# A change to a kernel

A Trainium2 kernel in raw Bass. Each change is traced through the code before it is run; then its result is given, and at the end why.

## The inputs

From the reference program:

~~~python
kernel_name = 'mk_seq_postln_d1_jaxref_r8_b17c87'
_drawn_inputs = setup_inputs
def setup_inputs(seed: int=0):
    np.random.seed(seed)
    _w = jnp.asarray
    def _L0_attn_setup():
        import jax, jax.numpy as jnp
        import numpy as np
        B, N, D = (8, 128, 512)
        H = 8
        HEAD_DIM = D // H
        E = HEAD_DIM // H
        key = jax.random.key(seed)
        ks = jax.random.split(key, 7)
        s = 0.02
        return {'x': jax.random.normal(ks[0], (B, N, D), dtype=jnp.float32), 'Wqk_w': jax.random.normal(ks[1], (2 * HEAD_DIM, D), dtype=jnp.float32) * s, 'Wqk_b': jnp.zeros((2 * HEAD_DIM,), dtype=jnp.float32), 'Wv_w': jax.random.normal(ks[2], (HEAD_DIM, D), dtype=jnp.float32) * s, 'Wv_b': jnp.zeros((HEAD_DIM,), dtype=jnp.float32), 'Wo_w': jax.random.normal(ks[3], (D, HEAD_DIM), dtype=jnp.float32) * s, 'Wo_b': jnp.zeros((D,), dtype=jnp.float32)}
    _L0_attn_in = _L0_attn_setup()
    def _L0_ffn_setup():
        import jax, jax.numpy as jnp
        import numpy as np
        H = 512
        I = 1792
        G = 128
        def dequant(q, s, g=G):
            O, In = q.shape
            return (q.reshape(O, In // g, g).astype(s.dtype) * s[:, :, None]).reshape(O, In)
        key = jax.random.key(seed)
        ks = jax.random.split(key, 7)
        x = jax.random.normal(ks[0], (2, 256, H), dtype=jnp.float32)
        def mk_qlinear(kq, ksc, out_d, in_d):
            q = jax.random.randint(kq, (out_d, in_d), -8, 8, dtype=jnp.int32)
            s = jax.random.uniform(ksc, (out_d, in_d // G), dtype=jnp.float32, minval=0.005, maxval=0.02)
            return (q, s)
        gate_q, gate_s = mk_qlinear(ks[1], ks[2], I, H)
        up_q, up_s = mk_qlinear(ks[3], ks[4], I, H)
        down_q, down_s = mk_qlinear(ks[5], ks[6], H, I)
        return {'x': x, 'gate_q': gate_q, 'gate_s': gate_s, 'up_q': up_q, 'up_s': up_s, 'down_q': down_q, 'down_s': down_s}
    _L0_ffn_in = _L0_ffn_setup()
    _d = {'L0_attn_x': _L0_attn_in['x'], 'L0_attn_Wqk_w': _L0_attn_in['Wqk_w'], 'L0_attn_Wqk_b': _L0_attn_in['Wqk_b'], 'L0_attn_Wv_w': _L0_attn_in['Wv_w'], 'L0_attn_Wv_b': _L0_attn_in['Wv_b'], 'L0_attn_Wo_w': _L0_attn_in['Wo_w'], 'L0_attn_Wo_b': _L0_attn_in['Wo_b'], 'L0_ffn_gate_q': _L0_ffn_in['gate_q'], 'L0_ffn_gate_s': _L0_ffn_in['gate_s'], 'L0_ffn_up_q': _L0_ffn_in['up_q'], 'L0_ffn_up_s': _L0_ffn_in['up_s'], 'L0_ffn_down_q': _L0_ffn_in['down_q'], 'L0_ffn_down_s': _L0_ffn_in['down_s']}
    _x0 = _d['L0_attn_x']
    _d['L0_attn_x'] = jax.random.normal(jax.random.fold_in(jax.random.key(seed), 1), (2, 1024, 512), dtype=_x0.dtype)
    del _x0
    return _d
def setup_inputs(seed=0):
    import zlib
    import numpy as np
    out = dict(_drawn_inputs(seed))
    spreads = {'L0_attn_Wqk_b': (0.0, 0.8), 'L0_attn_Wv_b': (0.0, 0.8), 'L0_attn_Wo_b': (0.0, 0.1)}
    factors = {'L0_attn_Wqk_w': 8.0, 'L0_attn_Wv_w': 8.0, 'L0_attn_Wo_w': 8.0}
    for name, (base, spread) in spreads.items():
        noise = np.random.default_rng([zlib.crc32(name.encode()), seed]).standard_normal(out[name].shape)
        drawn = base * np.exp(spread * noise) if base else spread * noise
        out[name] = jnp.asarray(drawn.astype(out[name].dtype))
    for name, factor in factors.items():
        out[name] = (out[name] * factor).astype(out[name].dtype)
    return out
~~~

## The kernel

This version passes the check below. Parts that the changes do not touch are left out, as marked.

~~~python
from contextlib import ExitStack
import numpy as np
import concourse.bass as bass
from concourse import mybir
ALU = mybir.AluOpType
ACT = mybir.ActivationFunctionType
F32 = mybir.dt.float32
F16 = mybir.dt.float16
BF16 = mybir.dt.bfloat16
I32 = mybir.dt.int32
AX = mybir.AxisListType
P = 128
B, N, D = 2, 1024, 512
T = B * N
H, E = 8, 8
HD = H * E
I = 1792
C = D // P
G = I // P
TB = 512
NB = T // TB
BT = TB // P
KT = N // P
SLOTS = 12
KR = SLOTS * E
MROW = 9 * E
VC = 32
HG = 4
NG = H // HG
STEPS = NG * KT
ALL = NB * STEPS
FG = HG * BT * 2
FIRST = NB * NG * FG
AHEAD = FG + 14
TILES = NB * G
LAG = 6
NM = LAG + 2
EPS = 1e-5
WSCALE = 1024.0
MINUS_ONES = float(np.array([0xBF80BF80], np.uint32).view(np.float32)[0])
def build(nc, x, xT, wqkT, bqk, wvT, bv, woT, gq, gs, uq, us, dq, ds, out):
    ctx = ExitStack()
    with ctx:
        def sb(name, shape, dt):
            return ctx.enter_context(nc.sbuf_tensor(name, shape, dt))
        def sem(name):
            return ctx.enter_context(nc.semaphore(name))
        stack = [sb(f"stack{b}", [P, 2, H * N], BF16) for b in range(B)]
        ks = [stack[b][0:KR, 0, :].rearrange("p (h n) -> p h n", h=H) for b in range(B)]
        qs = [stack[b][0:KR, 1, :].rearrange("p (k h n) -> p k h n", k=N // TB, h=H) for b in range(B)]
        wd = stack[0][:, :, 0:G * D].bitcast(F16).rearrange("p s (g n) -> p s g n", g=G)
        mparts = stack[1][:, 0, 0:2 * NM * TB].bitcast(F16).rearrange("p (s k n) -> p s k n", s=2, k=NM)
        yt = stack[1][:, 1, 0:2 * BT * TB].bitcast(F32).rearrange("p (t n) -> p t n", t=BT)
        arena = sb("arena", [P, NB, C * TB], F32)
# ... lines 55 to 96 left out
        ps = ctx.enter_context(nc.psum_tensor("ps", [P, 8, TB], F32))
        bank = [ps[:, k, :] for k in range(8)]
        AVB, GUB = 6, 4
        RING, TAIL_RING = (4, 5, 7), (0, 1, 2)
        ds_scaled = nc.dram_tensor("ds_scaled", [G, D], F32, kind="Internal").ap()
# ... lines 102 to 110 left out
        s_sds = sem("down_scales_multiplied")
        s_sdd = sem("down_scales_stored")
        s_dq = [sem(f"down_q_loaded{k}") for k in range(2)]
        s_dsb = [sem(f"down_scales_spread{k}") for k in range(2)]
        s_id = sem("identity_ready")
        s_fill = sem("stack_rows_filled")
        s_zero = sem("v_zeroed")
        s_const = sem("constants_set")
        s_proj = sem("projection_full")
        s_projr = sem("projection_read")
        s_vt = sem("v_transposed")
        s_vc = sem("v_placed")
        s_split = sem("qk_residual_ready")
        s_parts = sem("qk_parts_ready")
        s_stk = [sem(f"k_and_q_block0_stacked{b}") for b in range(B)]
        s_stp = sem("rest_of_k_stacked0")
        s_stq = [sem(f"q_block1_stacked{b}") for b in range(B)]
        s_rf = sem("ring_full")
        s_rr = {"dve": sem("ring_read_by_dve"), "act": sem("ring_read_by_act")}
        s_mxc = sem("maxima_combined")
        s_msp = sem("maxima_split")
        s_mrow = sem("max_parts_ready")
        s_mld = [sem(f"max_rows_in_stack{g}") for g in range(NG)]
        s_scf = sem("scores_full")
        s_exp = sem("exp_done")
        s_av = sem("av_step_done")
        s_ave = sem("av_evacuated")
        s_rec = sem("denominators_inverted")
        s_bn = sem("ln_stats_of_tile")
        s_st = sem("ln_mean_variance_ready")
        s_ve = sem("ln_variance_plus_eps")
        s_rstd = sem("ln_inverse_ready")
        s_x1 = sem("x1_ready")
        s_hi = sem("x1t_high_ready")
        s_lo = sem("x1t_low_ready")
# ... lines 146 to 155 left out
        s_mh = sem("inner_high_ready")
        s_ml = sem("inner_low_ready")
        s_dn = sem("down_tile_done")
        s_dnl = sem("down_last_bank_done")
        s_ye = sem("down_evacuated")
        s_y = sem("down_added")
        s_res = sem("result_ready")
        s_out = sem("output_stored")
        block = ctx.enter_context(nc.Block())
        def ring_at(n):
            first = [("first", AHEAD + 4 * n + j, 0) for j in range(4) if AHEAD + 4 * n + j < FIRST]
            other = []
            f, r = divmod(n + 3, KT)
            if r == 0 and f < NB * NG:
                other.append(("M", f, 0))
            f, r = divmod(n - 9, KT)
            if r == 0 and 0 <= f:
                other.append(("avT", f, 0))
            u, r = divmod(n - STEPS, STEPS)
            if 0 <= u < NB - 1:
                if r == 2:
# ... lines 177 to 179 left out
                if r in X1T_AT:
                    other.append(("x1T", u, X1T_AT.index(r)))
            return first[0:2] + other + first[2:4]
        WO_AT, X1T_AT = (4, 6, 7, 8), (12, 13, 14, 15)
        before = [("first", n, 0) for n in range(AHEAD)]
        before.insert(FG + 5, ("M", 0, 0))
        tail = [("avT", NB * NG - 1, 0), ("attT", NB - 1, 0)] + [("wo", NB - 1, k) for k in range(BT)] \
            + [None, None, None] + [("x1T", NB - 1, c) for c in range(C)]
        def tail_at(t, half):
            i = 2 * t + half
            return [tail[i]] if i < len(tail) and tail[i] else []
        ring_order = before + [use for n in range(ALL) for use in ring_at(n)]
        BEFORE_TAIL = len(ring_order)
        ring_order = ring_order + [use for use in tail if use]
        ring_index = {use: i for i, use in enumerate(ring_order)}
        def ring_bank(*use):
            i = ring_index[use]
            return bank[RING[i % 3] if i < BEFORE_TAIL else TAIL_RING[i % 3]]
        def ring_count(*use):
            return ring_index[use] + 1
        def reader(use):
            return "act" if use[0] in ("attT", "x1T") else "dve"
        read_counts = []
        for i, use in enumerate(ring_order):
            read_counts.append(1 + sum(reader(other) == reader(use) for other in ring_order[:i]))
        def wait_read(engine, *use):
            engine.wait_ge(s_rr[reader(use)], read_counts[ring_index[use]])
        def wait_ring_read(engine, end):
            for name in ("dve", "act"):
                engine.wait_ge(s_rr[name], sum(reader(use) == name for use in ring_order[:end]))
        def k_slot(engine, b, i, j, done):
            r = (3 * i + j) * E
            engine.dma_start(ks[b][r:r + E, :, :], part[j][HD:2 * HD, :]).then_inc(done, 16)
        def q_slot(engine, b, i, j, block):
            r = (3 * i + j) * E
            engine.dma_start(qs[b][r:r + E, block, :, :], part[i][0:HD, block * TB:(block + 1) * TB])\
                  .then_inc((s_stk, s_stq)[block][b], 16)
        @block.sync
        def _(sp):
            def load_xt(b):
                for k in range(2):
                    if b == 0 and k == 0:
                        sp.dma_start(wqk_s[:], wqkT).then_inc(s_wqk, 16)
                    for c in range(C):
                        q0 = (2 * b + k) * TB
                        sp.dma_start(xt[k][:, c, :], xT[c, :, q0:q0 + TB]).then_inc(s_xt[k][c], 16)
                    if b == 0 and k == 0:
                        sp.dma_start(bqk_s[:], bqk).then_inc(s_bqk, 16)
            load_xt(0)
            sp.dma_start(wv_s[:], wvT).then_inc(s_wv, 16)
            sp.dma_start(bv_s[:], bv).then_inc(s_wv, 16)
            sp.wait_ge(s_fill, 2)
            for i in range(3):
                sp.wait_ge(s_parts, i + 1)
                for j in range(3):
                    q_slot(sp, 0, i, j, 0)
            for j in range(3):
                sp.wait_ge(s_parts, 3 + j + 1)
                k_slot(sp, 0, 0, j, s_stk[0])
            sp.wait_ge(s_proj, 3)
            load_xt(1)
            for i in range(3):
                for j in range(3):
                    q_slot(sp, 0, i, j, 1)
            sp.dma_start(wo_s[:], woT).then_inc(s_wo, 16)
            def max_rows(f):
                u, g = divmod(f, NG)
                sp.wait_ge(s_mrow, f + 1)
                sp.wait_ge(s_rf, ring_count("first", (f + 1) * FG - 1, 0))
                b, k = divmod(u, N // TB)
                for i in range(3):
                    dst = qs[b][MROW + i:MROW + i + 1, k, g * HG:(g + 1) * HG, :]
                    sp.dma_start(dst, mp[:, f % 2, i, :]).then_inc(s_mld[g], 16)
            max_rows(0)
            sp.dma_start(gs_s[:], gs).then_inc(s_sc, 16)
            sp.dma_start(us_s[:], us).then_inc(s_sc, 16)
            sp.dma_start(sdr[:], ds).then_inc(s_sdr, 16)
            max_rows(1)
            sp.dma_start(x1[:, 0:8, :], x[0:8].rearrange("t p n -> p t n")).then_inc(s_x[0], 16)
            max_rows(2)
            max_rows(3)
            sp.wait_ge(s_stk[1], 16 * 18)
            sp.wait_ge(s_stq[1], 16 * 9)
            sp.wait_ge(s_vt, B)
            sp.dma_start(x1[:, 8:16, :], x[8:16].rearrange("t p n -> p t n")).then_inc(s_x[1], 16)
            for f in range(4, NB * NG):
                max_rows(f)
            for blk in range(NB - 1):
                sp.wait_ge(s_res, BT * (blk + 1))
                sp.dma_start(out[blk * BT:(blk + 1) * BT].rearrange("t p n -> p t n"),
                             x1[:, blk * BT:(blk + 1) * BT, :]).then_inc(s_out, 16)
            for t in range(T // P - BT, T // P):
                sp.wait_ge(s_res, t + 1)
                sp.dma_start(out[t], x1[:, t, :]).then_inc(s_out, 16)
            sp.wait_ge(s_out, 16 * (NB - 1 + BT))
        @block.gpsimd
        def _(pool):
            nc.gpsimd.memset(ident[:], 0.0).then_inc(s_id, 1)
# ... lines 278 to 281 left out
            def fill(b):
                for k, value in enumerate((MINUS_ONES, 0.0)):
                    if 2 * b + k:
                        pool.wait_ge(s_fill, 2 * b + k)
                    nc.gpsimd.memset(stack[b][64:96, k, :].bitcast(F32), value).then_inc(s_fill, 1)
            fill(0)
            def inverse(n, tiles=slice(0, BT)):
                pool.wait_ge(s_st, n + 1)
                nc.gpsimd.tensor_scalar(veps[:, tiles], mv[:, tiles, 1], EPS, None, ALU.add).then_inc(s_ve, 1)
                pool.wait_ge(s_ve, n + 1)
                nc.gpsimd.tensor_tensor(rstd[:, tiles], veps[:, tiles], mhalf[:, tiles], ALU.pow).then_inc(s_rstd, 1)
            def load_down(g):
                if g >= 2:
                    pool.wait_ge(s_w32, g - 1)
                pool.dma_start(dqs[:, g % 2, :], dq[g]).then_inc(s_dq[g % 2], 16)
                pool.dma_start(dsb[:, g % 2, :], ds_scaled[g:g + 1, :].to_broadcast([P, D])).then_inc(s_dsb[g % 2], 16)
            def down_weights(g):
                if g + 1 < G:
                    load_down(g + 1)
                pool.wait_ge(s_dq[g % 2], 16 * (g // 2 + 1))
                pool.wait_ge(s_dsb[g % 2], 16 * (g // 2 + 1))
                if g:
                    pool.wait_ge(s_wl, g)
                else:
                    pool.wait_ge(s_fill, 4)
                nc.gpsimd.tensor_tensor(w32[:], dqs[:, g % 2, :], dsb[:, g % 2, :], ALU.mult).then_inc(s_w32, 1)
                if g == 0:
                    pool.wait_ge(s_scf, 2 * ALL // B)
                pool.wait_ge(s_w32, g + 1)
                nc.gpsimd.tensor_copy(wd[:, 0, g, :], w32[:]).then_inc(s_wh, 1)
                pool.wait_ge(s_wh, g + 1)
                nc.gpsimd.tensor_tensor(wd[:, 1, g, :], w32[:], wd[:, 0, g, :], ALU.subtract).then_inc(s_wl, 1)
                pool.wait_ge(s_wl, g + 1)
            for j in range(3):
                pool.wait_ge(s_parts, 3 + j + 1)
                for i in (1, 2):
                    k_slot(pool, 0, i, j, s_stp)
            pool.wait_ge(s_stk[0], 16 * 12)
            pool.wait_ge(s_stp, 16 * 6)
            for c in range(C):
                pool.dma_start(wg[:, c, :], gq[c]).then_inc(s_gu, 16)
                pool.dma_start(wu[:, c, :], uq[c]).then_inc(s_gu, 16)
            fill(1)
            pool.wait_ge(s_fill, 4)
            pool.wait_ge(s_projr, 5)
            pool.wait_ge(s_stq[0], 16 * 9)
            nc.gpsimd.tensor_copy(part[0], qkf).then_inc(s_parts, 1)
            pool.wait_ge(s_parts, 7)
            nc.gpsimd.tensor_tensor(res1, qkf, part[0], ALU.subtract).then_inc(s_split, 1)
            pool.wait_ge(s_split, 3)
            nc.gpsimd.tensor_copy(part[1], res1).then_inc(s_parts, 1)
            pool.wait_ge(s_parts, 8)
            nc.gpsimd.tensor_tensor(part[2], res1, part[1], ALU.subtract).then_inc(s_parts, 1)
            pool.wait_ge(s_parts, 9)
            for i in range(3):
                for j in range(3):
                    k_slot(pool, 1, i, j, s_stk[1])
                    q_slot(pool, 1, i, j, 0)
            for i in range(3):
                for j in range(3):
                    q_slot(pool, 1, i, j, 1)
            pool.wait_ge(s_sds, 1)
            pool.dma_start(ds_scaled, sdr[:]).then_inc(s_sdd, 16)
            pool.wait_ge(s_sdd, 16)
            def x1_low(u, c):
                pool.wait_ge(s_hi, u * C + c + 1)
                wait_read(pool, "x1T", u, c)
                nc.gpsimd.tensor_tensor(x1t[u][:, 1, c, :], x32[:, c, :], x1t[u][:, 0, c, :], ALU.subtract)\
                  .then_inc(s_lo, 1)
            inverse(0)
            load_down(0)
            for c in range(C):
                x1_low(0, c)
            for g in range(G):
                down_weights(g)
                if g == 3:
# ... lines 358 to 365 left out
            def inner_low(t):
                pool.wait_ge(s_mh, t + 1)
                if t:
                    pool.wait_ge(s_ml, t)
                if t >= NM:
                    pool.wait_ge(s_dn, t - NM + 1)
                nc.gpsimd.tensor_tensor(mparts[:, 1, t % NM, :], sg[t % 2], mparts[:, 0, t % NM, :],
                                        ALU.subtract).then_inc(s_ml, 1)
            def sums(t):
                for acc, half, summed, done in ((ag, bg, s_gsum, 3), (au, bu, s_usum, 4)):
                    pool.wait_ge(s_gud, 4 * t + done)
                    nc.gpsimd.tensor_tensor(acc[t % 2], acc[t % 2], half[t % 2], ALU.add).then_inc(summed, 1)
            for t in range(TILES + 1):
                blk, i = divmod(t, G)
                if t == 3:
                    inverse(NB - 1)
                if t:
                    inner_low(t - 1)
                if t < TILES:
                    sums(t)
                for half in range(2):
                    for use in tail_at(t, half):
                        if use[0] == "x1T":
                            x1_low(*use[1:])
                if t < TILES and blk and i == G - 1:
                    inverse(NB + blk - 1)
                if blk and t < TILES and LAG <= i < LAG + BT:
# ... lines 393 to 399 left out
        def _(act):
            def project(b):
                for k in range(2):
                    act.wait_ge(s_proj, 3 * b + k + 1)
                    if b and k == 0:
                        act.wait_ge(s_parts, 6)
                    nc.scalar.activation(qkf[:, k * TB:(k + 1) * TB], bank[k], ACT.Identity, bias=bqk_s[:])\
                      .then_inc(s_projr, 1)
# ... lines 408 to 410 left out
                else:
                    act.wait_ge(s_wv, 32)
                nc.scalar.activation(vtmp, bank[2], ACT.Identity, bias=bv_s[:]).then_inc(s_projr, 1)
            def exps(n):
                for pair in range(2):
                    pi = 2 * n + pair
                    act.wait_ge(s_scf, pi + 1)
                    if n >= 2:
                        act.wait_ge(s_av, n - 1)
                    nc.scalar.activation(pbuf[:, pi % 4, :].rearrange("p (a n) -> p a n", a=2),
                                         ps[:, 2 * (pi % 2):2 * (pi % 2) + 2, :], ACT.Exp).then_inc(s_exp, 1)
            def av_out(f):
                act.wait_ge(s_av, (f + 1) * KT)
                if f >= 2:
                    act.wait_ge(s_rf, ring_count("avT", f - 2, 0))
                nc.scalar.activation(avt[:, f % 2, :], bank[AVB], ACT.Copy).then_inc(s_ave, 1)
            def x1_high(u, c):
                act.wait_ge(s_rf, ring_count("x1T", u, c))
                if u == 2:
                    act.wait_ge(s_av, 2 * STEPS)
                nc.scalar.activation(x1t[u][:, 0, c, :], ring_bank("x1T", u, c), ACT.Copy).then_inc(s_hi, 1)
                if u:
                    act.wait_ge(s_lo, C * (u - 1) + c + 1)
                nc.scalar.activation(x32[:, c, :], ring_bank("x1T", u, c), ACT.Copy).then_inc(s_rr["act"], 1)
            def att_out(u):
                act.wait_ge(s_rf, ring_count("attT", u, 0))
                nc.scalar.activation(attT[:], ring_bank("attT", u, 0)[0:KR, :], ACT.Copy).then_inc(s_rr["act"], 1)
            def ring_use(kind, u, k):
                if kind == "x1T":
                    x1_high(u, k)
                if kind == "attT":
                    att_out(u)
# ... lines 443 to 447 left out
            for n in range(ALL):
                exps(n)
                if n and n % KT == 0:
                    av_out(n // KT - 1)
                for use in ring_at(n):
                    ring_use(*use)
            av_out(NB * NG - 1)
            def silu(t):
                act.wait_ge(s_gsum, t + 1)
                if t >= 2:
                    act.wait_ge(s_ml, t - 1)
                nc.scalar.activation(sg[t % 2], ag[t % 2], ACT.Silu).then_inc(s_silu, 1)
            def inner_high(t):
                act.wait_ge(s_mul, t + 1)
                if t >= NM:
                    act.wait_ge(s_dn, t - NM + 1)
                nc.scalar.activation(mparts[:, 0, t % NM, :], sg[t % 2], ACT.Copy).then_inc(s_mh, 1)
            def down_out(k, blk):
                act.wait_ge(s_dn, G * (blk + 1))
                if blk:
                    act.wait_ge(s_y, BT * (blk - 1) + k + 1)
                nc.scalar.activation(yt[:, k, :], bank[k], ACT.Copy, scale=1.0 / WSCALE).then_inc(s_ye, 1)
            act.wait_ge(s_sc, 32)
            act.wait_ge(s_av, ALL)
            def scale_group(t, c):
                i = t % G
                for n, (dst, scl) in enumerate((((ag, bg)[c // 2], gs_s), ((au, bu)[c // 2], us_s))):
                    act.wait_ge(s_guf, 8 * t + 2 * c + n + 1)
                    if t >= 2:
                        act.wait_ge(((s_silu, s_mul), (s_gsum, s_usum))[c // 2][n], t - 1)
                    elif t == 1 and c:
                        act.wait_ge(s_w32, G)
                    nc.scalar.activation(dst[t % 2], bank[GUB + n], ACT.Copy, scale=scl[:, i, c:c + 1])\
                      .then_inc(s_a0, 1)
            for t in range(TILES + 1):
                blk, i = divmod(t, G)
                if t < TILES:
                    scale_group(t, 0)
                for use in tail_at(t, 0):
                    ring_use(*use)
                if t:
                    silu(t - 1)
                if t < TILES:
                    scale_group(t, 2)
                if t:
                    inner_high(t - 1)
                for use in tail_at(t, 1):
                    ring_use(*use)
                if t < TILES and blk and i == LAG - 1:
                    for k in range(BT):
                        down_out(k, blk - 1)
        @block.tensor
        def _(pe):
            def projections(b):
                def qk(k, c):
                    pe.wait_ge(s_xt[k][c], 16 * (b + 1))
                    if b and c == 0:
                        pe.wait_ge(s_projr, 3 * b)
                    mm = nc.tensor.matmul(bank[k], wqk_s[:, c, :], xt[k][:, c, :], start=(c == 0), stop=(c == C - 1))
                    if c == C - 1:
                        mm.then_inc(s_proj, 1)
                def v(c):
                    for k in range(2):
                        mm = nc.tensor.matmul(bank[2][k * HD:(k + 1) * HD, :], wv_s[:, c, :], xt[k][:, c, :],
                                              start=(c == 0), stop=(c == C - 1))
                    if c == C - 1:
                        mm.then_inc(s_proj, 1)
                def vt():
                    pe.wait_ge(s_projr, 3 * (b + 1))
                    if b:
                        pe.wait_ge(s_vc, 2 * b)
                    else:
                        pe.wait_ge(s_id, 2)
                    for t in range(BT):
                        mm = nc.tensor.transpose(bank[3][:, t * P:(t + 1) * P], vtmp[:, t * P:(t + 1) * P], ident[:])
                    mm.then_inc(s_vt, 1)
                return [(qk, k, c) for k in range(2) for c in range(C)] + [(v, c) for c in range(C)] + [(vt,)]
            def first_pass(n):
                u, r = divmod(n, H * BT * 2)
                h, r = divmod(r, BT * 2)
                qt, half = divmod(r, 2)
                b, k = divmod(u, N // TB)
                if n == 0:
                    pe.wait_ge(s_stk[0], 16 * 12)
                    pe.wait_ge(s_stp, 16 * 6)
                elif n % (4 * FG) == 0:
                    pe.wait_ge(s_stk[b], 16 * 18)
                elif n % (2 * FG) == 0:
                    pe.wait_ge(s_stq[b], 16 * 9)
                nc.tensor.matmul(ring_bank("first", n, 0), qs[b][:, k, h, qt * P:(qt + 1) * P],
                                 ks[b][:, h, half * TB:(half + 1) * TB], start=True, stop=True).then_inc(s_rf, 1)
            def ring_use(kind, u, k):
                if ring_index[kind, u, k] >= 3:
                    wait_read(pe, *ring_order[ring_index[kind, u, k] - 3])
                if (kind, u, k) == tail[0]:
                    pe.wait_ge(s_exp, 2 * ALL)
                dst = ring_bank(kind, u, k)
                if kind == "first":
                    first_pass(u)
                    return
                if kind == "M":
                    pe.wait_ge(s_mxc, u + 1)
                    mm = nc.tensor.transpose(dst[0:HG * BT, 0:P], mx[:, u % 2, :], ident[:])
                elif kind == "avT":
                    pe.wait_ge(s_ave, u + 1)
                    for t in range(BT):
                        mm = nc.tensor.transpose(dst[:, t * P:(t + 1) * P], avt[:, u % 2, t * P:(t + 1) * P], ident[:])
                elif kind == "attT":
                    wait_read(pe, "avT", NG * u + 1, 0)
                    for t in range(BT):
                        mm = nc.tensor.transpose(dst[0:KR, t * P:(t + 1) * P], att[:, t, :], ident[:])
                elif kind == "wo":
                    if k == 0:
                        pe.wait_ge(s_wo, 16)
                        wait_read(pe, "attT", u, 0)
                    mm = nc.tensor.matmul(dst, attT[:, k * P:(k + 1) * P], wo_s[:], start=True, stop=True)
                else:
                    pe.wait_ge(s_x1, u + 1)
                    for t in range(BT):
                        mm = nc.tensor.transpose(dst[:, t * P:(t + 1) * P], x1[:, u * BT + t, k * P:(k + 1) * P],
                                                 ident[:])
                mm.then_inc(s_rf, 1)
            def scores(n, pair):
                u, s = divmod(n, STEPS)
# ... lines 572 to 580 left out
                for j in range(2):
                    h = g * HG + 2 * pair + j
                    mm = nc.tensor.matmul(bank[2 * (pi % 2) + j], ks[b][:, h, kt * P:(kt + 1) * P],
                                          qs[b][:, k, h, :], start=True, stop=True)
                mm.then_inc(s_scf, 1)
            def av(n):
                u, s = divmod(n, STEPS)
# ... lines 588 to 590 left out
                if n == 0:
                    pe.wait_ge(s_vc, 2 * B)
                if kt == 0 and n:
                    pe.wait_ge(s_ave, n // KT)
                for j in range(HG):
                    mm = nc.tensor.matmul(bank[AVB][j * VC:(j + 1) * VC, :], vst[b][:, kt, g * HG + j, :],
                                          pbuf[:, (2 * n + j // 2) % 4, (j % 2) * TB:(j % 2 + 1) * TB],
                                          start=(kt == 0), stop=(kt == KT - 1))
                mm.then_inc(s_av, 1)
            def piece(p):
                p[0](*p[1:])
            pe.wait_ge(s_wqk, 16)
            for n, p in enumerate(projections(0)):
                if n == 2 * C:
                    pe.wait_ge(s_wv, 32)
                piece(p)
            later = projections(1)
            for n, use in enumerate(before):
                ring_use(*use)
                if n >= 8 and n % 2 and later:
                    piece(later.pop(0))
            for n in range(ALL):
# ... lines 613 to 619 left out
                    ring_use(*use)
                if n:
                    av(n - 1)
                for use in uses[max(1, len(uses) - late):]:
                    ring_use(*use)
            av(ALL - 1)
            def down(t):
                blk, i = divmod(t, G)
                pe.wait_ge(s_ml, t + 1)
                if t == 0:
                    pe.wait_ge(s_wl, G)
                    wait_ring_read(pe, len(ring_order))
                if i == 0 and blk:
                    pe.wait_ge(s_ye, BT * blk)
                for k in range(BT):
                    for n, (a, w) in enumerate(((0, 0), (0, 1), (1, 0))):
                        mm = nc.tensor.matmul(bank[k], mparts[:, a, t % NM, k * P:(k + 1) * P], wd[:, w, i, :],
                                              start=(i == 0 and n == 0), stop=(i == G - 1 and n == 2))
                    if t == TILES - 1:
                        mm.then_inc(s_dnl, 1)
                if t < TILES - 1:
                    mm.then_inc(s_dn, 1)
            pe.wait_ge(s_gu, 16 * 2 * C)
            wait_ring_read(pe, BEFORE_TAIL)
            for t in range(TILES + LAG):
                blk, i = divmod(t, G)
                if t < TILES and i == 0:
                    pe.wait_ge(s_hi, C * (blk + 1))
                    pe.wait_ge(s_lo, C * (blk + 1))
                if t < TILES:
                    for j in range(8):
                        c, n = divmod(j, 2)
                        w = (wg, wu)[n]
                        if j >= 4 or t:
                            pe.wait_ge((s_a0, s_gud)[c % 2], 4 * t + 2 * (c // 2) + n - 1)
                        elif j == AVB - GUB:
                            pe.wait_ge(s_ave, NB * NG)
                        for a in range(2):
                            mm = nc.tensor.matmul(bank[GUB + j % 4], w[:, c, i * P:(i + 1) * P], x1t[blk][:, a, c, :],
                                                  start=(a == 0), stop=(a == 1))
                        mm.then_inc(s_guf, 1)
                        if j in (2, 6):
                            for use in tail_at(t, j // 4):
                                ring_use(*use)
                if t >= LAG:
                    down(t - LAG)
        @block.vector
        def _(dve):
            nc.vector.memset(mhalf[:], -0.5).then_inc(s_const, 1)
            nc.vector.memset(att[:], 0.0).then_inc(s_zero, 1)
            nc.vector.memset(arena[:, 2:4, :], 0.0).then_inc(s_zero, 1)
            dve.wait_ge(s_zero, 2)
            nc.vector.memset(att[:, :, HD:HD + 1], 1.0)
            for b in range(B):
                nc.vector.memset(vst[b][:, :, :, E:E + 1], float(HD) ** 0.5)
            def split(k):
                cols = slice(k * TB, (k + 1) * TB)
                dve.wait_ge(s_projr, k + 1)
                nc.vector.tensor_copy(part[0][:, cols], qkf[:, cols]).then_inc(s_parts, 1)
                dve.wait_ge(s_parts, 3 * k + 1)
                nc.vector.tensor_tensor(res1[:, cols], qkf[:, cols], part[0][:, cols], ALU.subtract)\
                  .then_inc(s_split, 1)
                dve.wait_ge(s_split, k + 1)
                nc.vector.tensor_copy(part[1][:, cols], res1[:, cols]).then_inc(s_parts, 1)
                dve.wait_ge(s_parts, 3 * k + 2)
                nc.vector.tensor_tensor(part[2][:, cols], res1[:, cols], part[1][:, cols], ALU.subtract)\
                  .then_inc(s_parts, 1)
            def place_v(b):
                dve.wait_ge(s_vt, b + 1)
                for k in range(2):
                    src = bank[3].rearrange("p (t k h e) -> p t k h e", t=BT, k=2, h=H)[:, :, k, :, :]
                    nc.vector.tensor_copy(vst[b][:, k * BT:(k + 1) * BT, :, 0:E], src).then_inc(s_vc, 1)
            def reduce(n):
                f, r = divmod(n, HG * BT * 2)
                qh, half = divmod(r, 2)
                dve.wait_ge(s_rf, ring_count("first", n, 0))
                nc.vector.tensor_reduce(mxh[:, f % 2, qh, half:half + 1], ring_bank("first", n, 0), AX.X, ALU.max)\
                  .then_inc(s_rr["dve"], 1)
            def combine(f):
                wait_read(dve, "first", (f + 1) * FG - 1, 0)
                if f >= 2:
                    dve.wait_ge(s_rf, ring_count("M", f - 2, 0))
                nc.vector.tensor_tensor(mx[:, f % 2, :], mxh[:, f % 2, :, 0], mxh[:, f % 2, :, 1], ALU.max)\
                  .then_inc(s_mxc, 1)
# ... lines 704 to 718 left out
            def normalise(f):
                dve.wait_ge(s_rf, ring_count("avT", f, 0))
                g = f % NG
                src = ring_bank("avT", f, 0).rearrange("p (t h v) -> p t h v", t=BT, h=HG)
                nc.vector.reciprocal(rec[:], src[:, :, :, E]).then_inc(s_rec, 1)
                dve.wait_ge(s_rec, f + 1)
                dst = att[:, :, g * HG * E:(g + 1) * HG * E].rearrange("p t (h e) -> p t h e", h=HG)
                nc.vector.tensor_tensor(dst, src[:, :, :, 0:E], rec[:].unsqueeze(3).to_broadcast([P, BT, HG, E]),
                                        ALU.mult).then_inc(s_rr["dve"], 1)
            def add_attention(u, t):
                dve.wait_ge(s_rf, ring_count("wo", u, t))
                if t == 0:
                    dve.wait_ge(s_x[u * TB // N], 16)
                x1_t = x1[:, u * BT + t, :]
                nc.vector.tensor_tensor(x1_t, ring_bank("wo", u, t), x1_t, ALU.add).then_inc(s_rr["dve"], 1)
                wait_read(dve, "wo", u, t)
                nc.vector.bn_stats(st[:, t, :], x1_t).then_inc(s_bn, 1)
            def mean_variance(n):
                dve.wait_ge(s_bn, BT * (n + 1))
                for t in range(BT):
                    op = nc.vector.bn_aggr(mv[:, t, :], st[:, t, :])
                op.then_inc(s_st, 1)
            def apply(n, done):
                blk = n % NB
                dve.wait_ge(s_rstd, n + 1)
                for t in range(BT):
                    x1_t = x1[:, blk * BT + t, :]
                    op = nc.vector.tensor_scalar(x1_t, x1_t, mv[:, t, 0:1], rstd[:, t:t + 1], ALU.subtract, ALU.mult)
                    if done is s_res:
                        op.then_inc(s_res, 1)
                if done is not s_res:
                    op.then_inc(done, 1)
            split(0)
            split(1)
            place_v(0)
            def ring_use(kind, u, k):
                if kind == "first":
                    reduce(u)
                    if (u + 1) % FG == 0:
                        combine(u // FG)
                elif kind == "M":
                    split_max(u)
                elif kind == "avT":
                    normalise(u)
                elif kind == "wo":
                    add_attention(u, k)
            for n, use in enumerate(before):
                ring_use(*use)
                if n == AHEAD - 2:
                    place_v(1)
            for n in range(ALL):
                for use in ring_at(n):
                    ring_use(*use)
                if n == 12:
                    dve.wait_ge(s_sdr, 16)
                    nc.vector.tensor_scalar(sdr[:], sdr[:], WSCALE, None, ALU.mult).then_inc(s_sds, 1)
                if n > STEPS and n % STEPS == 8:
                    mean_variance(n // STEPS - 1)
                if n > STEPS and n % STEPS == 10:
                    apply(n // STEPS - 1, s_x1)
            def product(t):
                dve.wait_ge(s_silu, t + 1)
                dve.wait_ge(s_usum, t + 1)
                nc.vector.tensor_tensor(sg[t % 2], sg[t % 2], au[t % 2], ALU.mult).then_inc(s_mul, 1)
            def stats(blk, t):
                dve.wait_ge(s_y, BT * blk + t + 1)
                nc.vector.bn_stats(st[:, t, :], x1[:, blk * BT + t, :]).then_inc(s_bn, 1)
            for t in range(TILES + 1):
                blk, i = divmod(t, G)
                for c in (1, 3):
                    for n, (acc, scl) in enumerate((((ag, bg)[c // 2], gs_s), ((au, bu)[c // 2], us_s))):
                        if t < TILES:
                            dve.wait_ge(s_guf, 8 * t + 2 * c + n + 1)
                            dve.wait_ge(s_a0, 4 * t + c + n)
                            nc.vector.scalar_tensor_tensor(out=acc[t % 2], in0=bank[GUB + 2 + n],
                                                           scalar=scl[:, i, c:c + 1], in1=acc[t % 2],
                                                           op0=ALU.mult, op1=ALU.add).then_inc(s_gud, 1)
                    for use in tail_at(t, c // 2):
                        ring_use(*use)
                    if c == 1 and t:
                        product(t - 1)
                if t == 2:
                    mean_variance(NB - 1)
                if t == 3:
                    apply(NB - 1, s_x1)
                if t < TILES and blk and LAG + 3 <= i < LAG + 3 + BT:
                    stats(blk - 1, i - LAG - 3)
                if t < TILES and blk and i == LAG + 2 + BT:
                    mean_variance(NB + blk - 1)
                if blk >= 2 and i == 0:
                    apply(NB + blk - 2, s_res)
            for k in range(BT):
                n = (NB - 1) * BT + k
                dve.wait_ge(s_dnl, k + 1)
                nc.vector.scalar_tensor_tensor(out=x1[:, n, :], in0=bank[k], scalar=1.0 / WSCALE, in1=x1[:, n, :],
                                               op0=ALU.mult, op1=ALU.add).then_inc(s_y, 1)
                stats(NB - 1, k)
                dve.wait_ge(s_bn, BT * (2 * NB - 1) + k + 1)
                nc.vector.bn_aggr(mv[:, k, :], st[:, k, :]).then_inc(s_st, 1)
            for k in range(BT):
                x1_t = x1[:, (NB - 1) * BT + k, :]
                dve.wait_ge(s_rstd, 2 * NB + k)
                nc.vector.tensor_scalar(x1_t, x1_t, mv[:, k, 0:1], rstd[:, k:k + 1], ALU.subtract, ALU.mult)\
                  .then_inc(s_res, 1)
def kernel(L0_attn_x, L0_attn_Wqk_w, L0_attn_Wqk_b, L0_attn_Wv_w, L0_attn_Wv_b, L0_attn_Wo_w, L0_attn_Wo_b,
           L0_ffn_gate_q, L0_ffn_gate_s, L0_ffn_up_q, L0_ffn_up_s, L0_ffn_down_q, L0_ffn_down_s):
# ... lines 825 to 851 left out
    args = [nc.dram_tensor(name, a.shape, mybir.dt.from_np(a.dtype), kind="ExternalInput").ap()
            for name, a in arrays.items()]
    out = nc.dram_tensor("out", (T // P, P, D), F32, kind="ExternalOutput").ap()
# ... lines 855 to 858 left out
~~~

## The check

Each version is built for the chip and then run in the instruction-level simulator with its race detector on. The run must end, and the outputs must be finite and agree with the reference within bounds. A version can fail by a data race, a semaphore race, a deadlock, NaN or inf, wrong values, a read of memory that it has not written, or a refusal by the build. The simulator fills memory that was never written with NaN and refuses most reads of bytes that still belong to an earlier tile.

## Change 1, to the kernel above

~~~diff
--- before.py
+++ after.py
@@ -34,6 +34,7 @@
 AHEAD = FG + 14
 TILES = NB * G
 LAG = 6
+LAST = 3
 NM = LAG + 2
 EPS = 1e-5
 WSCALE = 1024.0
@@ -123,7 +124,7 @@
         s_split = sem("qk_residual_ready")
         s_parts = sem("qk_parts_ready")
         s_stk = [sem(f"k_and_q_block0_stacked{b}") for b in range(B)]
-        s_stp = sem("rest_of_k_stacked0")
+        s_stp = sem("rest_stacked0")
         s_stq = [sem(f"q_block1_stacked{b}") for b in range(B)]
         s_rf = sem("ring_full")
         s_rr = {"dve": sem("ring_read_by_dve"), "act": sem("ring_read_by_act")}
@@ -210,10 +211,10 @@
         def k_slot(engine, b, i, j, done):
             r = (3 * i + j) * E
             engine.dma_start(ks[b][r:r + E, :, :], part[j][HD:2 * HD, :]).then_inc(done, 16)
-        def q_slot(engine, b, i, j, block):
+        def q_slot(engine, b, i, j, block, done):
             r = (3 * i + j) * E
             engine.dma_start(qs[b][r:r + E, block, :, :], part[i][0:HD, block * TB:(block + 1) * TB])\
-                  .then_inc((s_stk, s_stq)[block][b], 16)
+                  .then_inc(done, 16)
         @block.sync
         def _(sp):
             def load_xt(b):
@@ -231,16 +232,17 @@
             sp.wait_ge(s_fill, 2)
             for i in range(3):
                 sp.wait_ge(s_parts, i + 1)
-                for j in range(3):
-                    q_slot(sp, 0, i, j, 0)
+                for j in range(2):
+                    q_slot(sp, 0, i, j, 0, s_stk[0])
             for j in range(3):
                 sp.wait_ge(s_parts, 3 + j + 1)
-                k_slot(sp, 0, 0, j, s_stk[0])
+                for i in range(2):
+                    k_slot(sp, 0, i, j, s_stk[0])
             sp.wait_ge(s_proj, 3)
             load_xt(1)
             for i in range(3):
                 for j in range(3):
-                    q_slot(sp, 0, i, j, 1)
+                    q_slot(sp, 0, i, j, 1, s_stq[0])
             sp.dma_start(wo_s[:], woT).then_inc(s_wo, 16)
             def max_rows(f):
                 u, g = divmod(f, NG)
@@ -312,10 +314,12 @@
                 pool.wait_ge(s_wh, g + 1)
                 nc.gpsimd.tensor_tensor(wd[:, 1, g, :], w32[:], wd[:, 0, g, :], ALU.subtract).then_inc(s_wl, 1)
                 pool.wait_ge(s_wl, g + 1)
+            for i in range(3):
+                pool.wait_ge(s_parts, i + 1)
+                q_slot(pool, 0, i, 2, 0, s_stp)
             for j in range(3):
                 pool.wait_ge(s_parts, 3 + j + 1)
-                for i in (1, 2):
-                    k_slot(pool, 0, i, j, s_stp)
+                k_slot(pool, 0, 2, j, s_stp)
             pool.wait_ge(s_stk[0], 16 * 12)
             pool.wait_ge(s_stp, 16 * 6)
             for c in range(C):
@@ -336,10 +340,10 @@
             for i in range(3):
                 for j in range(3):
                     k_slot(pool, 1, i, j, s_stk[1])
-                    q_slot(pool, 1, i, j, 0)
+                    q_slot(pool, 1, i, j, 0, s_stk[1])
             for i in range(3):
                 for j in range(3):
-                    q_slot(pool, 1, i, j, 1)
+                    q_slot(pool, 1, i, j, 1, s_stq[1])
             pool.wait_ge(s_sds, 1)
             pool.dma_start(ds_scaled, sdr[:]).then_inc(s_sdd, 16)
             pool.wait_ge(s_sdd, 16)
@@ -483,6 +487,9 @@
                 blk, i = divmod(t, G)
                 if t < TILES:
                     scale_group(t, 0)
+                if t < TILES and blk and i == LAG:
+                    down_out(2, blk - 1)
+                    down_out(3, blk - 1)
                 for use in tail_at(t, 0):
                     ring_use(*use)
                 if t:
@@ -494,8 +501,8 @@
                 for use in tail_at(t, 1):
                     ring_use(*use)
                 if t < TILES and blk and i == LAG - 1:
-                    for k in range(BT):
-                        down_out(k, blk - 1)
+                    down_out(0, blk - 1)
+                    down_out(1, blk - 1)
         @block.tensor
         def _(pe):
             def projections(b):
@@ -632,13 +639,14 @@
                 if i == 0 and blk:
                     pe.wait_ge(s_ye, BT * blk)
                 for k in range(BT):
-                    for n, (a, w) in enumerate(((0, 0), (0, 1), (1, 0))):
-                        mm = nc.tensor.matmul(bank[k], mparts[:, a, t % NM, k * P:(k + 1) * P], wd[:, w, i, :],
-                                              start=(i == 0 and n == 0), stop=(i == G - 1 and n == 2))
-                    if t == TILES - 1:
-                        mm.then_inc(s_dnl, 1)
-                if t < TILES - 1:
-                    mm.then_inc(s_dn, 1)
+                    mm = down_bank(t, k)
+                mm.then_inc(s_dn, 1)
+            def down_bank(t, k):
+                i = t % G
+                for n, (a, w) in enumerate(((0, 0), (0, 1), (1, 0))):
+                    mm = nc.tensor.matmul(bank[k], mparts[:, a, t % NM, k * P:(k + 1) * P], wd[:, w, i, :],
+                                          start=(i == 0 and n == 0), stop=(i == G - 1 and n == 2))
+                return mm
             pe.wait_ge(s_gu, 16 * 2 * C)
             wait_ring_read(pe, BEFORE_TAIL)
             for t in range(TILES + LAG):
@@ -661,8 +669,13 @@
                         if j in (2, 6):
                             for use in tail_at(t, j // 4):
                                 ring_use(*use)
-                if t >= LAG:
+                if LAG <= t < TILES + LAG - LAST:
                     down(t - LAG)
+            pe.wait_ge(s_ml, TILES)
+            for k in range(BT):
+                for t in range(TILES - LAST, TILES):
+                    mm = down_bank(t, k)
+                mm.then_inc(s_dnl, 1)
         @block.vector
         def _(dve):
             nc.vector.memset(mhalf[:], -0.5).then_inc(s_const, 1)
~~~

### Trace

1. The diff in order.
- `LAST = 3` is a new constant.
- `s_stp` gets a new string name.
- `q_slot` takes `done` instead of picking the semaphore.
- SP's batch 0: q block 0 for j = 0, 1 only; k copies for i = 0, 1. All use `s_stk[0]`. Block 1 q copies name `s_stq[0]`.
- Pool's batch 0: new q copies with j = 2 for i = 0, 1, 2 into `qs[0]` block 0, and k copies for i = 2 only. All use `s_stp`.
- Pool's batch 1: the same copies with explicit semaphores.
- ACT: `down_out(0)` and `down_out(1)` stay at i = LAG-1; 2 and 3 move to i = LAG, after `scale_group(t, 0)`.
- PE: `down` calls `down_bank`; the last three tiles run bank by bank after the loop, with `s_dnl`.

2. Do the counts on the stack semaphores still match? SP gives `s_stk[0]` 3*2 q copies and 3*2 k copies, 12 in all. Pool gives `s_stp` 3 q and 3 k, 6 in all. PE and Pool wait for `16 * 12` and `16 * 6`, the full totals, so no partial DMA count is relied on. Block 1 gives `s_stq[0]` nine, matching `16 * 9`. For batch 1, `s_stk[1]` gets 18 and `s_stq[1]` nine. The nine (i, j) pairs are each covered once for q and for k. Counts close.

3. Are the sources ready? `part[i][0:HD, 0:TB]` is written by DVE in `split(0)`, which raises `s_parts` to 1, 2, 3; Pool waits `i + 1` before each q copy. The k copy reads all columns and waits `3 + j + 1`, after `split(1)`. SP's added k copy for i = 1 sits under the same wait. The later overwrite of `part[0]` by Pool comes after its waits on `s_stk[0]`, `s_stp` and `s_stq[0]`, which cover every batch 0 reader. Sources close.

4. Are the destinations free? Row r = (3 * i + j) * E. The new Pool q copies have (0,2) r = 16, (1,2) r = 40 and (2,2) r = 64. The first two lie below partition 64. The third writes partitions 64 to 71 of `stack[0][:, 1, :]`, block 0. `fill(0)` does `memset(stack[b][64:96, k, :].bitcast(F32), value)` for k = 0, then k = 1, so the second memset covers exactly those bytes with 0.0.

5. Does anything order that second memset before the (2,2) q copy? In `fill(0)`, k = 0 has no wait, and k = 1 is preceded by `pool.wait_ge(s_fill, 1)`, which proves only the first memset done. The second raises `s_fill` to 2. Pool then defines functions and comes straight to `pool.wait_ge(s_parts, i + 1)` and the q copies. Pool's first wait for `s_fill` at 2 is inside `fill(1)`, after these copies.

6. Could `s_parts` at 3 carry the order indirectly? It comes from DVE's `split(0)`, which needs `s_projr` 1 from ACT, which needs `s_proj` 1 from PE, which needs `s_wqk` and `s_xt[0][c]`. SP issues those loads in `load_xt(0)`, before its own `sp.wait_ge(s_fill, 2)`. PE's `vt()` waits `s_id` but comes after the first `s_proj` increments, and `s_id` is raised by the identity work ahead of `fill`. DVE's path up to `s_parts` 3 has no printed wait on Pool. So no chain runs through `s_fill` 2.

7. Does Pool's own order suffice? The Trainium skill's GPSIMD page says completion of an instruction gates what waits on its semaphore and does not hold back the next Pool instruction; cores start the next one independently. The copy's bytes are moved by DMA engines, with descriptors from cores 0 and 1, while partitions 64 to 71 are memset by core 4. Issue order is therefore not completion order. The memset may land zeros over the q part, or at least the two writes are unordered. In practice the projection takes longer than the memset, but nothing enforces it.

8. Was the same hole there for k? The Pool k copy (2,2) writes `stack[0][64:72, 0, :]`, filled by the first memset, and `s_fill` 1 was awaited by Pool inside `fill(0)`. That copy is ordered. SP's q copy (2,2) used to stand behind `sp.wait_ge(s_fill, 2)`; moving it to Pool left that wait behind. The remaining SP copies, block 1 (2,2) included, still follow that wait.

9. Do the moved `down_out` calls cycle? Take blk = 1, t = 20. ACT runs `scale_group(20, 0)` on `s_guf` 161 and 162, from PE's j = 0, 1. Then `down_out(2, 0)` waits `s_dn` 14, raised by down(13) in PE's tile 19. PE's down(14), at the end of tile 20, waits `s_ye` 4. PE's j = 4 to 7 need `s_a0` and `s_gud` up to 4t+2, which come from `scale_group(20, 0)` and DVE's c = 1. DVE's `product(19)` waits for silu, now behind the two evacuations, themselves free. For blk = 2 and 3 the extra wait is `s_y` of the previous block, long past. The `s_ye` order 0, 1, 2, 3 is kept. The Pool consumer in the y addition is left out and not guessed at. No cycle in the printed lines.

10. Is the down tail complete? TILES = 56, LAG = 6. The loop calls `down` for t = 6 to 58, tiles 0 to 52, so `s_dn` reaches 53. The largest waits are 55 - 8 + 1 = 48 and 14 * 3 = 42. Tiles 53, 54, 55 (i = 11, 12, 13) follow `pe.wait_ge(s_ml, TILES)`, in slots 5, 6, 7, which no later tile overwrites. Start is false for all, stop only at i = 13, n = 2. Each bank raises `s_dnl` once after its nine matmuls, and DVE reads bank k on k + 1 while PE is in later banks. `down_bank` is defined before its first call. The tail closes.

11. Weighing: the down changes and semaphore totals hold. The fault is the (2,2) q copy on Pool against the second memset of `fill(0)`: two writes of `stack[0][64:72, 1, :]` with no ordering wait. It is missing on every schedule as an ordering, though values may well come out right by timing. A race detector should meet it early, before any output. The forecast is a data race.

Verdict before the run: it fails with a data race (chance of passing: 10 in 100).

### Result

The version failed with a data race.

~~~text
RaceCondition: Single-core race (core 0)
WRITE(stack0) without proper synchronization with prior op WRITE(stack0) which is Pool instruction #9, but this WRITE is only synchronized with Pool instructions through #8. The current op is SDMA packets on SWDGE queue 0 (qPoolDynamic) engines 0,1,2,3,4,5,6,7 (#2 on engine 0).
Prior Instruction I-175 :  PL Memset wait:S[stack_rows_filled]>=1 out=[dt.float32@stack0_set+528384:[[8192, 32], [1, 4096]]] mode=Const constant=0  update:S[stack_rows_filled]++1
Current Instruction I-181 :  PL DMACopy wait:S[qk_parts_ready]>=3 out=[dt.bfloat16@stack0_set+1056768:[[16384, 8], [512, 8], [1, 512]]] in=[dt.bfloat16@x1_set+14336:[[16384, 64], [1, 1], [1, 512]]] queue=qPoolDynamic mode=Copy oob_is_err=True cce_op=AluOpType.bypass single_packet=False ant_dge_precooked=False  update:S[rest_stacked0]+=16
~~~

## Trying a fix

Step 5 found it: I-175 is the second memset of `fill(0)`, Pool instruction #9; I-181 is the (2,2) q copy, ordered only through #8. The copy needs `s_fill` at 2 first; a wait ahead of Pool's new loop supplies it.

~~~diff
--- before.py
+++ after.py
@@ -315,4 +315,5 @@
                 nc.gpsimd.tensor_tensor(wd[:, 1, g, :], w32[:], wd[:, 0, g, :], ALU.subtract).then_inc(s_wl, 1)
                 pool.wait_ge(s_wl, g + 1)
+            pool.wait_ge(s_fill, 2)
             for i in range(3):
                 pool.wait_ge(s_parts, i + 1)
~~~

`s_fill` reaches 2 only when both memsets of `fill(0)` are done, so all three q copies are ordered after them. Both increments come from earlier Pool instructions, so the wait cannot deadlock; `fill(1)` still raises the count to 3 and 4 later. The totals of 12 and 6 copies stay. The remaining risk is a second fault in the moved `down_out` calls or the down tail, partly beside left-out lines; their printed counts close. A pass is likely. Chance of passing: 89 in 100.

The patched version passed the check.

The pass confirms that the wait removes the reported race, and no later fault showed; the patched version was not run on a chip. The patch cures the fault and keeps the change's hunks. Those ran only together, so none is proven alone. The wait also stands before the (0,2) and (1,2) copies, whose rows lie below partition 64, so it gives up their possible overlap with the second memset.

## Why change 1 failed

The deciding rule is stated by the Trainium skill's GPSIMD page: completion gates what waits on an instruction's semaphore, and does not hold back the next Pool instruction. Issuing the memset and the copy from one engine is therefore not an order between their writes.

Before the change SP issued this copy, behind `sp.wait_ge(s_fill, 2)`; the move to Pool left that wait behind. Whether late zeros would replace the last q part on a chip is not run.

The trace in hindsight. Steps 5 and 6 decided it: `s_fill` at 2 is not awaited before the copy, and `s_parts` does not carry it.

Step 7 is false in "partitions 64 to 71 are memset by core 4". The memset's operand starts at partition 64 and cores count from there, so core 0 serves those partitions. Its "In practice the projection takes longer than the memset" is a guess; no printed time supports it.

Step 9 left the Pool side of the y addition open. The patched version keeps the moved `down_out` calls and the `down_bank` tail, so its pass settles those doubts for the check: no deadlock or wrong count showed there. Recounted, 161, 162, 53, 48 and 42 hold.

To carry over. When a DMA moves to another engine's queue, list every wait that stood before it on the old queue, including one placed ahead of the loop, and check that each order the copy still needs from them holds on the new queue, by a wait or an explicit drain there or through a chain of waits, even where the earlier access was issued by the same engine.
